# A change to a kernel

A Trainium2 kernel in raw Bass. Each change is traced through the code before it is run; then its result is given, and at the end why.

## The inputs

From the reference program:

~~~python
kernel_name = 'mk_gps_d1_gnn_r8_6ba634'
~~~

The reference program's inputs, by name, type and shape:

~~~text
x: float32 [6250, 256]
src: int32 [200000]
dst: int32 [200000]
L0_gnn_W_l: float32 [256, 256]
L0_gnn_b_l: float32 [256]
L0_gnn_W_r: float32 [256, 256]
L0_gnn_W_ln: float32 [256, 256]
L0_mix_w_qkv: float32 [256, 768]
L0_mix_b_qkv: float32 [768]
L0_mix_kln_g: float32 [32]
L0_mix_kln_b: float32 [32]
L0_mix_vln_g: float32 [32]
L0_mix_vln_b: float32 [32]
L0_mix_w1: float32 [256, 256]
L0_mix_b1: float32 [256]
L0_mix_w2: float32 [256, 256]
L0_mix_b2: float32 [256]
L0_ffn_Wr: float32 [256, 8]
L0_ffn_W1s: float32 [256, 1024]
L0_ffn_b1s: float32 [1024]
L0_ffn_W2s: float32 [1024, 256]
L0_ffn_b2s: float32 [256]
L0_ffn_W1p: float32 [8, 256, 1024]
L0_ffn_b1p: float32 [8, 1024]
L0_ffn_W2p: float32 [8, 1024, 256]
L0_ffn_b2p: float32 [8, 256]
~~~

## The kernel

This version passes the check below. Parts that the changes do not touch are left out, as marked.

~~~python
import concourse.bass as bass
from concourse import mybir
from contextlib import ExitStack
F32 = mybir.dt.float32
I32 = mybir.dt.int32
U32 = mybir.dt.uint32
ALU = mybir.AluOpType
ACT = mybir.ActivationFunctionType
AX = mybir.AxisListType.X
RMAX = bass.bass_isa.ReduceOp.max
IND = bass.IndirectOffsetOnAxis
ds = bass.ds
P = 128
NODES, D = 6250, 256
EDGES = 200000
NT = -(-NODES // P)
NP = NT * P
KD = D // P
U = 8
NG = -(-EDGES // (P * U))
HEADS, HC = 8, 32
NH2 = 2 * HEADS
F = 1024
KF = F // P
E, TOPK = 8, 2
STEPS = NT * TOPK + E
PADROWS = NP + P
SLOTS = (E - 1) * NP + (STEPS - NT) * P
EPS = 1e-5
XCH = 7
RW = D + 2
class Own:
    def __init__(self, eng, sem, ready):
        self.eng, self.sem, self.ready = eng, sem, ready
        self.done = eng.alloc_register("own_done")
        eng.reg_mov(self.done, 0)
    def step(self, ins, constant_wait=False):
        ins.then_inc(self.sem, 1)
        self.eng.reg_add(self.done, self.done, 1)
        if constant_wait:
            self.eng.wait_ge(*self.ready)
        self.eng.wait_ge(self.sem, self.done)
def gps_layer(nc, x, idx, dst, wl, bl, wr, wln, wkv, bkv, wq, bq, kvg, kvb, w1, b1, w2, b2, wrt,
# ... lines 44 to 46 left out
    with ctx:
        def sb(name, shape, dt=F32):
            return ctx.enter_context(nc.sbuf_tensor(name, shape, dt))
        def pb(name, shape):
            return ctx.enter_context(nc.psum_tensor(name, shape, F32))
        def sem(name):
            return ctx.enter_context(nc.semaphore(name))
        xn_d = nc.dram_tensor("xn_d", [NP, D], F32, kind="Internal").ap()
        xf_d = nc.dram_tensor("xf_d", [PADROWS, D], F32, kind="Internal").ap()
        slot_d = nc.dram_tensor("slot_d", [SLOTS, 2], I32, kind="Internal").ap()
# ... lines 57 to 69 left out
        tabf_s = sb("tabf_s", [1, 5, P])
# ... lines 71 to 90 left out
        x_s = region[:, 0:NT * D].rearrange("p (t d) -> p t d", d=D)
        w2p_s = region[:, :].rearrange("p (e j d) -> p e j d", e=E, d=D)
        late = sb("late", [P, NT * RW])
        agg_s = late[:, :].rearrange("p (t d) -> p t d", d=RW)
        dst_s = sb("dst_s", [P, NG * U], I32)
        idx_s = [sb(f"idx_s{h}", [P, U], I32) for h in range(2)]
        ring = [sb(f"ring{h}", [P, U, RW]) for h in range(2)]
        onehot = sb("onehot", [P, U, P])
        tile_i = sb("tile_i", [1, 2 * NG], I32)
        ext_s = onehot[:, 0:4, :].rearrange("p a b -> p (a b)")[:, 0:2 * NG]
        extr_s = onehot[:, 4:8, :].rearrange("p a b -> p (a b)")[:, 0:2 * NG]
        span_s = sb("span_s", [1, 2 * NG], I32)
        w1p_s = [late[:, h * KD * F:(h + 1) * KD * F].rearrange("p (k f) -> p k f", f=F) for h in range(2)]
        b2p_s, xg_s, yg_s = ([late[:, 2 * KD * F + (2 * i + h) * D:][:, 0:D] for h in range(2)] for i in range(3))
        slot_s = [sb(f"slot_s{h}", [P, 2], I32) for h in range(2)]
        b1p_s = [sb(f"b1p_s{h}", [P, KF]) for h in range(2)]
        work = sb("work", [P, 4, 2 * D])
        cen_s, sq_s, kvn_s, kvh_s = (work[:, i, :] for i in range(4))
        hid_s = work[:, 0:2, :].rearrange("p a (b c) -> p (a b) c", c=P)
        t1_s, t2_s, t3_s, t4_s = (work[:, 2 + i // 2, i % 2 * D:(i % 2 + 1) * D] for i in range(4))
        xt_s = sb("xt_s", [P, 4, P])
        xft_s = sb("xft_s", [P, KD, P])
        act_s = sb("act_s", [P, 4, P])
        xnr_s = sb("xnr_s", [P, D])
        mean_s = sb("mean_s", [P, D])
        st_s = sb("st_s", [P, XCH, 6])
        mv_s = sb("mv_s", [P, XCH, 2])
        ve_s = sb("ve_s", [P, NH2])
        sd_s = sb("sd_s", [P, NH2])
# ... lines 120 to 125 left out
        ohp_s = sb("ohp_s", [P, TOPK, E])
        sel_s = sb("sel_s", [P, E])
        base_s = sb("base_s", [P, E])
        rv_s = sb("rv_s", [P, 16])
        posi_s = sb("posi_s", [P, TOPK], I32)
        pay_s = sb("pay_s", [P, TOPK, 2], I32)
        tabi_s = sb("tabi_s", [1, 2, P], I32)
        nti_s = sb("nti_s", [1, 2, E], I32)
        ntf_s = sb("ntf_s", [1, 4, E])
        p_agg = pb("p_agg", [P, 512])
        p_t = pb("p_t", [P, 4, P])
        p_a = pb("p_a", [P, 4, P])
        p_b = pb("p_b", [P, 2, D])
        p_c = pb("p_c", [P, 2, D])
        p_h = [pb(f"p_h{i}", [P, 4, P]) for i in range(2)]
        p_y = pb("p_y", [P, 2, D])
        p_kv = p_a[:, :, :].rearrange("p a b -> p (a b)")
        names = """wts const xin xn xnst aggz ext extr span own_dve
            idx0 idx1 oneh pass_ added used0 used1
            kvx kvt kvtc proj cen sq ssq ve sd rsr kvh kvs kvm at atc bqk bqc m1p m1 c1p c1
            xr xnr mean tm tc sage mix1 relu g1 gnn mix2 x2 ve2 sd2 xf xfst txf xfc lg h gl y o ost
            mx ex sel cnt pay sc tab w2p
            slot0 slot1 w1p0 w1p1 xg0 xg1 yt ytc yh ygl yy yg0 yg1 scat""".split()
        S = {n: sem(f"s_{n}") for n in names}
        s_row = [[sem(f"s_row{h}_{u}") for u in range(U)] for h in range(2)]
        block = ctx.enter_context(nc.Block())
        def rows(ap, t, n=P):
            return ap[ds(t * n, n), :]
        loads = [(id_s[:, :], ident), (triu_s[:, :], triu), (valid_s[:, :], valid), (iota_s[:, :], iota),
                 (tcol_s[:, :], tcol), (eoff_s[:, :], eoff), (dst_s[:, :], dst), (wl_s[:, :, :], wl),
# ... lines 156 to 160 left out
        WTS = 16 * len(loads)
        @block.sync
        def _(sp):
            for c in range(NT // XCH):
                if c:
                    sp.wait_ge(S["xin"], 16 * c)
                sp.dma_start(x_s[:, c * XCH:(c + 1) * XCH, :],
                             x[c * XCH * P:(c + 1) * XCH * P, :].rearrange("(t p) d -> p t d", p=P)
                             ).then_inc(S["xin"], 16)
                if c == 0:
                    for to, of in loads:
                        sp.dma_start(to, of).then_inc(S["wts"], 16)
            sp.wait_ge(S["const"], 3)
            sp.dma_start(xf_d[NP:PADROWS, :], zero_s[:, :]).then_inc(S["xfst"], 16)
            sp.dma_start(out[NP:NP + P // 2, :], zero_s[0:P // 2, :]).then_inc(S["ost"], 16)
            sp.wait_ge(S["xnst"], 16 * (NT // XCH))
            sp.dma_start(w2p_s, w2p.rearrange("e (j p) d -> p e j d", p=P)).then_inc(S["w2p"], 16)
            def load_idx(it):
                for h in range(2):
                    sp.wait_ge(S[f"used{h}"], it + 1)
                    sp.dma_start(idx_s[h][:, :], idx[ds(2 * it + h, 1), :, :].squeeze(0)
                                 ).then_inc(S[f"idx{h}"], 16)
            with sp.Fori(0, NT) as it:
                sp.wait_ge(S["kvt"], it + 1)
                sp.dma_start(xnr_s[:, :], rows(xn_d, it)).then_inc(S["kvx"], 16)
                load_idx(it)
            with sp.Fori(NT, NG // 2) as it:
                load_idx(it)
            with sp.Fori(0, NT) as p:
                sp.wait_ge(S["x2"], p + 1)
                sp.dma_start(xr_s[:, :], rows(x, p)).then_inc(S["xr"], 16)
                sp.dma_start(xnr_s[:, :], rows(xn_d, p)).then_inc(S["xnr"], 16)
                sp.wait_ge(S["xf"], p + 1)
                sp.dma_start(rows(xf_d, p), xf_s[:, :]).then_inc(S["xfst"], 16)
                sp.wait_ge(S["o"], p + 2)
                sp.dma_start(rows(out, p), o_s[:, :]).then_inc(S["ost"], 16)
            sp.wait_ge(S["tab"], 1)
            sp.wait_ge(S["sc"], 16 * (2 * NT + 1))
            with sp.Fori(0, STEPS // 2) as it:
                for h in range(2):
                    s = 2 * it + h
                    e = sp.value_load(tabi_s[0:1, 0, ds(s, 1)], min_val=0, max_val=E - 1)
                    o = sp.value_load(tabi_s[0:1, 1, ds(s, 1)], min_val=0, max_val=SLOTS - P)
                    sp.wait_ge(S["scat"], 16 * s + 16)
                    sp.dma_start(slot_s[h][:, :], slot_d[ds(o, P), :]).then_inc(S[f"slot{h}"], 16)
                    sp.dma_start(w1p_s[h][:, :, :], w1p[ds(e, 1), :, :].squeeze(0).rearrange("(k p) f -> p k f", p=P)
                                 ).then_inc(S[f"w1p{h}"], 16)
                    sp.dma_start(b1p_s[h][:, :], b1p[ds(e, 1), :, :].squeeze(0)).then_inc(S[f"w1p{h}"], 16)
                    sp.dma_start(b2p_s[h][:, :], b2p[ds(e, 1), :].to_broadcast([P, D])).then_inc(S[f"w1p{h}"], 16)
        @block.gpsimd
        def _(pool):
            nc.gpsimd.memset(ones_s[:, :], 1.0).then_inc(S["const"], 1)
            nc.gpsimd.memset(zero_s[:, :], 0.0).then_inc(S["const"], 1)
            nc.gpsimd.memset(ring[0][:, :, D:RW], 1.0)
            nc.gpsimd.memset(ring[1][:, :, D:RW], 1.0).then_inc(S["const"], 1)
            pool.dma_start(slot_d.rearrange("(p c) w -> p (c w)", p=P), slot0.rearrange("(p c) w -> p (c w)", p=P)
                           ).then_inc(S["sc"], 16)
            pool.wait_ge(S["const"], 3)
            for i in (2, 3):
                pool.dma_start(out[NP + i * P // 4:NP + (i + 1) * P // 4, :], zero_s[0:P // 4, :]
                               ).then_inc(S["scat"], 16)
            pool.wait_ge(S["ext"], 1)
            nc.gpsimd.partition_all_reduce(extr_s[:, :], ext_s[:, :], P, RMAX).then_inc(S["extr"], 1)
# ... lines 224 to 228 left out
            with pool.Fori(0, NG // 2) as it:
                for h in range(2):
                    pool.wait_ge(S["const"], 3)
                    pool.wait_ge(S[f"idx{h}"], turn16)
                    pool.wait_ge(S[f"used{h}"], turn)
                    for u in range(U):
                        pool.indirect_dma_start(
                            out=ring[h][:, u, 0:D], out_offset=None, in_=xn_d,
                            in_offset=IND(ap=idx_s[h][:, u:u + 1], axis=0)).then_inc(s_row[h][u], 16)
                pool.reg_add(turn, turn, 1)
                pool.reg_add(turn16, turn16, 16)
            pool.wait_ge(S["sc"], 16)
            pool.reg_mov(turn, 1)
            with pool.Fori(0, NT) as p:
                pool.wait_ge(S["const"], 3)
                pool.wait_ge(S["pay"], turn)
                for k in range(TOPK):
                    pool.indirect_dma_start(out=slot_d, out_offset=IND(ap=posi_s[:, k:k + 1], axis=0),
                                            in_=pay_s[:, k, :], in_offset=None).then_inc(S["sc"], 16)
                pool.reg_add(turn, turn, 1)
            pool.wait_ge(S["xfst"], 16 * NT + 16)
            pool.wait_ge(S["ost"], 16 * NT + 16)
            pool.reg_mov(turn, 1)
            pool.reg_mov(turn16, 16)
            turn2 = pool.alloc_register("turn2")
            pool.reg_mov(turn2, 2)
            done16 = pool.alloc_register("done16")
            pool.reg_mov(done16, 32)
            with pool.Fori(0, STEPS // 2) as it:
                for h in range(2):
                    pool.wait_ge(S["const"], 3)
                    pool.wait_ge(S[f"slot{h}"], turn16)
                    pool.indirect_dma_start(out=xg_s[h][:, :], out_offset=None, in_=xf_d,
                                            in_offset=IND(ap=slot_s[h][:, 0:1], axis=0)).then_inc(S[f"xg{h}"], 16)
                    pool.wait_ge(S["const"], 3)
                    pool.wait_ge(S[f"yg{h}"], turn if h == 0 else turn2)
                    pool.wait_ge(S["scat"], done16)
                    pool.indirect_dma_start(out=out, out_offset=IND(ap=slot_s[h][:, 0:1], axis=0),
                                            in_=yg_s[h][:, :], in_offset=None, compute_op=ALU.add
                                            ).then_inc(S["scat"], 16)
                    pool.reg_add(done16, done16, 16)
                pool.reg_add(turn, turn, 1)
                pool.reg_add(turn2, turn2, 1)
                pool.reg_add(turn16, turn16, 16)
            pool.wait_ge(S["scat"], 16 * STEPS + 32)
        @block.scalar
        def _(act):
            for n in ("kvtc", "sq"):
                act.sem_inc(S[n], 1)
            with act.Fori(0, NT // XCH) as c:
                act.wait_ge(S["ve"], c + 1)
                nc.scalar.activation(sd_s[:, 0:XCH], ve_s[:, 0:XCH], ACT.Sqrt).then_inc(S["sd"], 1)
                act.wait_ge(S["xn"], c + 1)
                act.dma_start(xn_d[ds(c * (XCH * P), XCH * P), :].rearrange("(t p) d -> p t d", p=P),
                              x_s[:, ds(c * XCH, XCH), :]).then_inc(S["xnst"], 16)
            with act.Fori(0, NT) as it:
                act.wait_ge(S["kvt"], it + 2)
                act.wait_ge(S["proj"], it + 1)
                nc.scalar.activation(xt_s[:, 0:2, :], p_t[:, 0:2, :], ACT.Copy).then_inc(S["kvtc"], 1)
                act.wait_ge(S["cen"], it + 2)
                nc.scalar.activation(sq_s[:, :], cen_s[:, :], ACT.Square).then_inc(S["sq"], 1)
                act.wait_ge(S["ve"], NT // XCH + 1 + it)
                nc.scalar.activation(sd_s[:, :], ve_s[:, :], ACT.Sqrt).then_inc(S["sd"], 1)
            act.wait_ge(S["bqk"], 1)
            nc.scalar.activation(c_s[:, 0:2], p_h[1][:, 0, 0:2], ACT.Copy).then_inc(S["bqc"], 1)
            for n in ("tc", "relu", "g1", "xfc", "gl", "ex"):
                act.sem_inc(S[n], 1)
            with act.Fori(0, NT) as p:
                act.wait_ge(S["tm"], p + 1)
                act.wait_ge(S["mix1"], p + 1)
                nc.scalar.activation(xt_s[:, :, :], p_t[:, :, :], ACT.Copy).then_inc(S["tc"], 1)
                act.wait_ge(S["sage"], p + 2)
                act.wait_ge(S["mix2"], p + 1)
# ... lines 302 to 311 left out
                act.wait_ge(S["cnt"], p + 1)
                nc.scalar.activation(xft_s[:, :, :], p_t[:, 0:KD, :], ACT.Copy).then_inc(S["xfc"], 1)
                act.wait_ge(S["mx"], p + 1)
                nc.scalar.activation(rt_s[:, 0, :], p_c[:, 0, 0:E], ACT.Exp, bias=rv_s[:, 1:2],
                                     accum_out=rv_s[:, 2:3]).then_inc(S["ex"], 1)
                act.wait_ge(S["y"], p + 1)
                for j in range(KF):
                    act.wait_ge(S["h"], p * KF + j + 1)
                    nc.scalar.activation(hid_s[:, j, :], p_h[j % 2][:, 0, :], ACT.Gelu,
                                         bias=b1s_s[:, j:j + 1]).then_inc(S["gl"], 1)
            act.sem_inc(S["ytc"], 1)
            act.sem_inc(S["ygl"], 1)
            with act.Fori(0, STEPS // 2) as it:
                for h in range(2):
                    s = 2 * it + h
                    act.wait_ge(S["yt"], s + 1)
                    act.wait_ge(S["yh"], s * KF + 1)
                    nc.scalar.activation(xft_s[:, :, :], p_t[:, 0:KD, :], ACT.Copy).then_inc(S["ytc"], 1)
                    act.wait_ge(S["yy"], s + 1)
                    act.wait_ge(S[f"w1p{h}"], 48 * (it + 1))
                    for j in range(KF):
                        act.wait_ge(S["yh"], s * KF + j + 2)
                        nc.scalar.activation(hid_s[:, j, :], p_h[j % 2][:, 0, :], ACT.Gelu,
                                             bias=b1p_s[h][:, j:j + 1]).then_inc(S["ygl"], 1)
        @block.vector
        def _(dve):
            V = nc.vector
            own = Own(dve, S["own_dve"], (S["const"], 3))
            for n in ("cen", "ssq", "x2", "o", "yg1"):
                dve.sem_inc(S[n], 1)
            V.memset(agg_s[:, :, :], 0.0)
            with dve.Fori(0, NT // XCH) as c:
                dve.wait_ge(S["xin"], 16 * c + 16)
                for j in range(XCH):
                    i = V.bn_stats(st_s[:, j, :], x_s[:, ds(c * XCH + j, 1), :])
                own.step(i, True)
                for j in range(XCH):
                    i = V.bn_aggr(mv_s[:, j, :], st_s[:, j, :])
                own.step(i)
                V.tensor_scalar(ve_s[:, 0:XCH], mv_s[:, :, 1:2].squeeze(2), EPS, None, ALU.add).then_inc(S["ve"], 1)
                dve.wait_ge(S["sd"], c + 1)
                own.step(V.reciprocal(rs_s[:, 0:XCH], sd_s[:, 0:XCH]))
# ... lines 354 to 359 left out
            own.step(V.tensor_reduce(ext_s[:, NG:], dst_s[:, :].rearrange("p (g u) -> p g u", u=U), AX, ALU.min))
            V.tensor_scalar(ext_s[:, NG:], ext_s[:, NG:], -1.0, None, ALU.mult).then_inc(S["ext"], 1)
            dve.wait_ge(S["extr"], 1)
            own.step(V.tensor_copy(tile_i[0:1, 0:NG], extr_s[0:1, 0:NG]))
# ... lines 364 to 370 left out
            dve.wait_ge(S["span"], 1)
            def aggregate(it, h):
                g = 2 * it + h
                hi = dve.value_load(span_s[0:1, ds(g, 1)], min_val=1, max_val=NT)
                lo = dve.value_load(span_s[0:1, ds(g + NG, 1)], min_val=0, max_val=NT - 1)
                with dve.Fori(lo, hi) as t:
                    t = dve.snap(t, min_val=0, max_val=NT - 1)
                    dve.wait_ge(S["pass_"], q)
                    V.scalar_tensor_tensor(
                        out=onehot[:, :, :], in0=dst_s[:, ds(g * U, U)].unsqueeze(2).to_broadcast([P, U, P]),
                        scalar=tcol_s[:, ds(t, 1)], in1=iota_s[:, :].unsqueeze(1).to_broadcast([P, U, P]),
                        op0=ALU.subtract, op1=ALU.is_equal).then_inc(S["oneh"], 1)
                    dve.wait_ge(S["added"], q)
                    dve.reg_add(q, q, 1)
                    dve.wait_ge(S["pass_"], q)
                    a = agg_s[:, ds(t, 1), :]
                    V.tensor_tensor(a, a, p_agg[:, 0:RW].unsqueeze(1), ALU.add).then_inc(S["added"], 1)
            with dve.Fori(0, NT) as it:
                aggregate(it, 0)
# ... lines 390 to 393 left out
                V.tensor_tensor(cen_s[:, :].rearrange("p (g c) -> p g c", c=HC), kv3,
                                hm_s[:, :].unsqueeze(2).to_broadcast([P, NH2, HC]), ALU.subtract).then_inc(S["cen"], 1)
                dve.wait_ge(S["sq"], it + 2)
                V.tensor_reduce(ve_s[:, :], sq_s[:, :].rearrange("p (g c) -> p g c", c=HC), AX, ALU.add
                                ).then_inc(S["ssq"], 1)
                dve.wait_ge(S["ssq"], it + 2)
                V.tensor_scalar(ve_s[:, :], ve_s[:, :], 1.0 / HC, EPS, ALU.mult, ALU.add).then_inc(S["ve"], 1)
                dve.wait_ge(S["sd"], NT // XCH + 1 + it)
                own.step(V.reciprocal(rs_s[:, :], sd_s[:, :]))
# ... lines 403 to 433 left out
            V.tensor_copy(m1_s[:, :, :], p_h[0][:, :, :].rearrange("p (c a) b -> p c (a b)", c=2))
            V.tensor_tensor(c1_s[:, :], p_h[1][:, 1, 0:2], b1_s[:, :], ALU.add).then_inc(S["c1"], 1)
            with dve.Fori(NT, NG // 2) as it:
                for h in range(2):
                    aggregate(it, h)
            with dve.Fori(0, NT) as p:
# ... lines 440 to 451 left out
                own.step(V.tensor_tensor(t4_s[:, :], t3_s[:, :], b2_s[:, :], ALU.add))
                V.tensor_tensor(x2_s[:, :], t2_s[:, :], t4_s[:, :], ALU.add).then_inc(S["x2"], 1)
                dve.wait_ge(S["x2"], p + 2)
                own.step(V.bn_stats(st_s[:, 0, :], x2_s[:, :]), True)
                own.step(V.bn_aggr(mv_s[:, 0, :], st_s[:, 0, :]))
                V.tensor_scalar(ve_s[:, 0:1], mv_s[:, 0, 1:2], EPS, None, ALU.add).then_inc(S["ve2"], 1)
                dve.wait_ge(S["sd2"], p + 1)
                own.step(V.reciprocal(rs_s[:, 0:1], sd_s[:, 0:1]))
# ... lines 460 to 463 left out
                own.step(V.reduce_max(rv_s[:, 0:1], p_c[:, 0, 0:E], AX))
                V.tensor_scalar(rv_s[:, 1:2], rv_s[:, 0:1], -1.0, None, ALU.mult).then_inc(S["mx"], 1)
                dve.wait_ge(S["ex"], p + 2)
                own.step(V.reciprocal(rv_s[:, 3:4], rv_s[:, 2:3]))
# ... lines 468 to 490 left out
                own.step(V.tensor_tensor(t1_s[:, :], p_y[:, 0, :], x2_s[:, :], ALU.add))
                V.tensor_tensor(o_s[:, :], t1_s[:, :], b2s_s[:, :], ALU.add).then_inc(S["o"], 1)
            own.step(V.tensor_tensor(ntf_s[:, 0, :], base_s[0:1, :], eoff_s[0:1, :], ALU.subtract))
            own.step(V.tensor_scalar(nti_s[:, 0, :], ntf_s[:, 0, :], float(P - 1), None, ALU.add))
# ... lines 495 to 501 left out
            for e in range(E - 1):
                end = ntf_s[:, 3, e:e + 1]
                own.step(V.tensor_scalar(tabf_s[:, 2, :], step_no, end, ntf_s[:, 1, e:e + 1], ALU.is_ge, ALU.mult))
                own.step(V.tensor_tensor(tabf_s[:, 1, :], tabf_s[:, 1, :], tabf_s[:, 2, :], ALU.add))
                own.step(V.scalar_tensor_tensor(out=tabf_s[:, 3, :], in0=step_no, scalar=end,
                                                in1=tabf_s[:, 0, :], op0=ALU.is_ge, op1=ALU.add))
                own.step(V.tensor_copy(tabf_s[:, 0, :], tabf_s[:, 3, :]))
            own.step(V.tensor_tensor(tabf_s[:, 2, :], step_no, tabf_s[:, 1, :], ALU.subtract))
            own.step(V.tensor_scalar(tabf_s[:, 2, :], tabf_s[:, 2, :], float(P), None, ALU.mult))
            own.step(V.tensor_copy(tabi_s[:, 0, :], tabf_s[:, 0, :]))
            V.scalar_tensor_tensor(out=tabi_s[:, 1, :], in0=tabf_s[:, 0, :], scalar=float(NP),
                                   in1=tabf_s[:, 2, :], op0=ALU.mult, op1=ALU.add).then_inc(S["tab"], 1)
            with dve.Fori(0, STEPS // 2) as it:
                for h in range(2):
                    s = 2 * it + h
                    gate = slot_s[h][:, 1:2].bitcast(F32)
                    dve.wait_ge(S[f"w1p{h}"], 48 * it + 48)
                    dve.wait_ge(S[f"slot{h}"], 16 * it + 16)
                    own.step(V.tensor_scalar((t1_s, t2_s)[h][:, :], b2p_s[h][:, :], gate, None, ALU.mult))
                    dve.wait_ge(S["yy"], s + 2)
                    dve.wait_ge(S["scat"], 16 * s + 16)
                    V.scalar_tensor_tensor(out=yg_s[h][:, :], in0=p_y[:, 0, :], scalar=gate, in1=(t1_s, t2_s)[h][:, :],
                                           op0=ALU.mult, op1=ALU.add).then_inc(S[f"yg{h}"], 1)
        @block.tensor
        def _(pe):
            mm = nc.tensor.matmul
            pe.wait_ge(S["wts"], WTS)
            pe.wait_ge(S["const"], 3)
            pe.wait_ge(S["span"], 1)
            for n in ("kvt", "proj", "kvs", "pass_", "used0", "used1"):
                pe.sem_inc(S[n], 1)
            q = pe.alloc_register("passes_pe")
            pe.reg_mov(q, 1)
            def aggregate(it, h):
                g = 2 * it + h
                hi = pe.value_load(span_s[0:1, ds(g, 1)], min_val=1, max_val=NT)
# ... lines 538 to 546 left out
                mm(p_c[:, 1, 0:2], id_s[:, :], ring[h][:, 0, D:RW], start=False, stop=False,
                   skip_group_check=True).then_inc(S[f"used{h}"], 1)
            def transpose(to, of):
                return nc.tensor.transpose(to, of, id_s[:, :])
            for bank in (p_b, p_c):
                mm(bank[:, 0, :], zero_s[:, 0:P], zero_s[:, :], start=True, stop=False, skip_group_check=True)
            with pe.Fori(0, NT) as it:
# ... lines 554 to 559 left out
                pe.wait_ge(S["kvtc"], it + 2)
                pe.wait_ge(S["cen"], it + 1)
                for k in range(KD):
                    mm(p_kv, xt_s[:, k, :], wkv_s[:, k, :], start=k == 0, stop=False)
                mm(p_kv, ones_s[0:1, :], bkv_s[:, :], start=False, stop=True).then_inc(S["proj"], 1)
                aggregate(it, 1)
                pe.wait_ge(S["kvh"], it + 1)
# ... lines 567 to 601 left out
            with pe.Fori(0, NT) as p:
# ... lines 603 to 617 left out
                m.then_inc(S["sage"], 1)
                pe.wait_ge(S["gl"], p * KF + 1)
                for j in range(KD):
                    for k in range(KD):
# ... lines 622 to 624 left out
                pe.wait_ge(S["relu"], p + 2)
                pe.wait_ge(S["x2"], p + 1)
                for j in range(KD):
                    m = mm(p_b[:, 0, :], act_s[:, j, :], wln_s[:, j, :], start=j == 0, stop=j == KD - 1)
# ... lines 629 to 641 left out
                m.then_inc(S["lg"], 1)
                def up(j):
                    pe.wait_ge(S["gl"], p * KF + max(j - 1, 0) + 1)
                    for k in range(KD):
                        m = mm(p_h[j % 2][:, 0, :], w1s_s[:, k, j * P:(j + 1) * P], xft_s[:, k, :],
                               start=k == 0, stop=k == KD - 1)
                    m.then_inc(S["h"], 1)
                def down(j):
                    pe.wait_ge(S["gl"], p * KF + j + 2)
                    return mm(p_y[:, 0, :], hid_s[:, j, :], w2s_s[:, j, :], start=j == 0, stop=j == KF - 1)
                up(0)
                up(1)
                for j in range(KF):
                    m = down(j)
                    if j + 2 < KF:
                        up(j + 2)
                m.then_inc(S["y"], 1)
                pe.wait_ge(S["sel"], p + 1)
                mm(p_c[:, 0, E:2 * E], triu_s[:, :], sel_s[:, :], start=True, stop=True)
                mm(p_c[:, 0, 2 * E:3 * E], ones_s[:, :], sel_s[:, :], start=True, stop=True).then_inc(S["cnt"], 1)
            pe.sem_inc(S["yh"], 1)
            pe.sem_inc(S["yy"], 1)
            pe.wait_ge(S["w2p"], 16)
            pe.wait_ge(S["tab"], 1)
            with pe.Fori(0, STEPS // 2) as it:
                for h in range(2):
                    s = 2 * it + h
                    e = pe.value_load(tabi_s[0:1, 0, ds(s, 1)], min_val=0, max_val=E - 1)
                    pe.wait_ge(S[f"xg{h}"], 16 * it + 16)
                    pe.wait_ge(S["ytc"], s + 1)
                    for k in range(KD):
                        m = transpose(p_t[:, k, :], xg_s[h][:, k * P:(k + 1) * P])
                    m.then_inc(S["yt"], 1)
                    pe.wait_ge(S["ytc"], s + 2)
                    pe.wait_ge(S[f"w1p{h}"], 48 * it + 48)
                    pe.wait_ge(S[f"yg{1 - h}"], it + 1)
                    def up(j):
                        pe.wait_ge(S["ygl"], s * KF + max(j - 1, 0) + 1)
                        for k in range(KD):
                            m = mm(p_h[j % 2][:, 0, :], w1p_s[h][:, k, j * P:(j + 1) * P], xft_s[:, k, :],
                                   start=k == 0, stop=k == KD - 1)
                        m.then_inc(S["yh"], 1)
                    def down(j):
                        pe.wait_ge(S["ygl"], s * KF + j + 2)
                        return mm(p_y[:, 0, :], hid_s[:, j, :],
                                  w2p_s[:, ds(e, 1), j, :].squeeze(1), start=j == 0, stop=j == KF - 1)
                    up(0)
                    up(1)
                    for j in range(KF):
                        m = down(j)
                        if j + 2 < KF:
                            up(j + 2)
                    m.then_inc(S["yy"], 1)
_WEIGHTS = ["wl", "bl", "wr", "wln", "wkv", "bkv", "wq", "bq", "kvg", "kvb", "w1", "b1", "w2", "b2", "wrt",
            "w1s", "b1s", "w2s", "b2s", "w1p", "b1p", "w2p", "b2p"]
_CONSTS = ["ident", "triu", "valid", "iota", "tcol", "eoff", "hmask", "slot0"]
def kernel(**inputs):
    import numpy as np
    import concourse.bacc as bacc
    from concourse.bass_utils import run_bass_kernel_spmd as run
    v = {k: np.asarray(a) for k, a in inputs.items()}
    def by_rows(w):
        return w.reshape(w.shape[0] // P, P, -1).transpose(1, 0, 2)
    def column(b):
        return b.reshape(-1, P).T
    def wide(b):
        return np.broadcast_to(b.reshape(1, -1), (P, b.size))
    qkv = v["L0_mix_w_qkv"].reshape(D, HEADS, 3, HC)
# ... lines 710 to 716 left out
    slot0 = np.zeros((SLOTS, 2), np.int32)
# ... lines 718 to 748 left out
    for name in ["x", "idx", "dst"] + _WEIGHTS + _CONSTS:
        arr = np.ascontiguousarray(a[name])
        arrays[f"in_{name}"] = arr
        args[name] = nc.dram_tensor(f"in_{name}", arr.shape, mybir.dt.from_np(arr.dtype), kind="ExternalInput").ap()
    out = nc.dram_tensor("out_rows", (PADROWS, D), F32, kind="ExternalOutput").ap()
# ... lines 754 to 757 left out
~~~

## The check

Each version is built for the chip and then run in the instruction-level simulator with its race detector on. The run must end, and the outputs must be finite and agree with the reference within bounds. A version can fail by a data race, a semaphore race, a deadlock, NaN or inf, wrong values, a read of memory that it has not written, or a refusal by the build. The simulator fills memory that was never written with NaN and refuses most reads of bytes that still belong to an earlier tile. The race detector takes semaphore waits and drains, with what follows from them, as order. Queue order serves between TensorE's matmuls and transposes, except in the row-tile case below; on another engine it does not order a compute instruction's write after an earlier compute instruction's read, whatever the distance. It also counts as data races, when nothing orders them, two engines on one PSUM bank and 32-partition quadrant, reads included; two matmuls from different row tiles of one tiling mode into one bank and quadrant; and two Pool instructions in which different Q7 cores both read or both write the same 16 partitions, the cores being counted from each operand's start partition. A wait on an engine's compute instruction covers its earlier compute instructions. Most reads of SBUF or PSUM bytes last written under another tensor's name are refused, padding included.

## Change 1, to the kernel above

~~~diff
--- before.py
+++ after.py
@@ -24,8 +24,9 @@
 KF = F // P
 E, TOPK = 8, 2
 STEPS = NT * TOPK + E
+AHEAD = 2
 PADROWS = NP + P
-SLOTS = (E - 1) * NP + (STEPS - NT) * P
+SLOTS = (E - 1) * NP + (STEPS + AHEAD - NT) * P
 EPS = 1e-5
 XCH = 7
 RW = D + 2
@@ -101,15 +102,25 @@
         extr_s = onehot[:, 4:8, :].rearrange("p a b -> p (a b)")[:, 0:2 * NG]
         span_s = sb("span_s", [1, 2 * NG], I32)
         w1p_s = [late[:, h * KD * F:(h + 1) * KD * F].rearrange("p (k f) -> p k f", f=F) for h in range(2)]
-        b2p_s, xg_s, yg_s = ([late[:, 2 * KD * F + (2 * i + h) * D:][:, 0:D] for h in range(2)] for i in range(3))
-        slot_s = [sb(f"slot_s{h}", [P, 2], I32) for h in range(2)]
-        b1p_s = [sb(f"b1p_s{h}", [P, KF]) for h in range(2)]
+        after = 2 * KD * F
+        xg_s, yg_s, gb2_s = ([late[:, after + (2 * i + h) * D:][:, 0:D] for h in range(2)] for i in range(3))
+        after += 6 * D
+        b2p_s = late[:, after:after + E * D].rearrange("p (e d) -> p e d", d=D)
+        b1p_s = late[:, after + E * D:after + E * (D + KF)].rearrange("p (e j) -> p e j", j=KF)
+        after += E * (D + KF)
+        slots_s = late[:, after:after + 2 * (STEPS + AHEAD)].bitcast(I32).rearrange("p (s w) -> p s w", w=2)
+        tick_s = late[0:1, after + 2 * (STEPS + AHEAD):][:, 0:KF]
+        gtok_s = [sb(f"gtok_s{h}", [P, 1], I32) for h in range(2)]
+        stok_s = [sb(f"stok_s{h}", [P, 1], I32) for h in range(2)]
+        gate_s = [sb(f"gate_s{h}", [P, 1]) for h in range(2)]
+        b1_h = [sb(f"b1_h{h}", [P, KF]) for h in range(2)]
         work = sb("work", [P, 4, 2 * D])
         cen_s, sq_s, kvn_s, kvh_s = (work[:, i, :] for i in range(4))
         hid_s = work[:, 0:2, :].rearrange("p a (b c) -> p (a b) c", c=P)
         t1_s, t2_s, t3_s, t4_s = (work[:, 2 + i // 2, i % 2 * D:(i % 2 + 1) * D] for i in range(4))
         xt_s = sb("xt_s", [P, 4, P])
         xft_s = sb("xft_s", [P, KD, P])
+        yxt_s = (xft_s[:, :, :], xt_s[:, 0:KD, :])
         act_s = sb("act_s", [P, 4, P])
         xnr_s = sb("xnr_s", [P, D])
         mean_s = sb("mean_s", [P, D])
@@ -129,7 +140,7 @@
         rv_s = sb("rv_s", [P, 16])
         posi_s = sb("posi_s", [P, TOPK], I32)
         pay_s = sb("pay_s", [P, TOPK, 2], I32)
-        tabi_s = sb("tabi_s", [1, 2, P], I32)
+        tabi_s = sb("tabi_s", [1, 3, P], I32)
         nti_s = sb("nti_s", [1, 2, E], I32)
         ntf_s = sb("ntf_s", [1, 4, E])
         p_agg = pb("p_agg", [P, 512])
@@ -140,12 +151,13 @@
         p_h = [pb(f"p_h{i}", [P, 4, P]) for i in range(2)]
         p_y = pb("p_y", [P, 2, D])
         p_kv = p_a[:, :, :].rearrange("p a b -> p (a b)")
+        y_bank = (p_y, p_b)
         names = """wts const xin xn xnst aggz ext extr span own_dve
             idx0 idx1 oneh pass_ added used0 used1
             kvx kvt kvtc proj cen sq ssq ve sd rsr kvh kvs kvm at atc bqk bqc m1p m1 c1p c1
             xr xnr mean tm tc sage mix1 relu g1 gnn mix2 x2 ve2 sd2 xf xfst txf xfc lg h gl y o ost
             mx ex sel cnt pay sc tab w2p
-            slot0 slot1 w1p0 w1p1 xg0 xg1 yt ytc yh ygl yy yg0 yg1 scat""".split()
+            slots bp w1p0 w1p1 gtok0 gtok1 bias0 bias1 xg0 xg1 yt ytc yh ygl yy yg0 yg1 scat""".split()
         S = {n: sem(f"s_{n}") for n in names}
         s_row = [[sem(f"s_row{h}_{u}") for u in range(U)] for h in range(2)]
         block = ctx.enter_context(nc.Block())
@@ -196,17 +208,31 @@
                 sp.dma_start(rows(out, p), o_s[:, :]).then_inc(S["ost"], 16)
             sp.wait_ge(S["tab"], 1)
             sp.wait_ge(S["sc"], 16 * (2 * NT + 1))
+            sp.dma_start(b1p_s, b1p.rearrange("e p j -> p e j")).then_inc(S["bp"], 16)
+            sp.dma_start(b2p_s, b2p.unsqueeze(0).to_broadcast([P, E, D])).then_inc(S["bp"], 16)
+            flag = sp.alloc_register("flag")
+            def load_w1p(h, s):
+                e = sp.value_load(tabi_s[0:1, 0, ds(s, 1)], min_val=0, max_val=E - 1)
+                sp.dma_start(w1p_s[h][:, :, :], w1p[ds(e, 1), :, :].squeeze(0).rearrange("(k p) f -> p k f", p=P)
+                             ).then_inc(S[f"w1p{h}"], 16)
+            for h in range(2):
+                load_w1p(h, h)
+            with sp.Fori(0, STEPS + AHEAD) as s:
+                o = sp.value_load(tabi_s[0:1, 1, ds(s, 1)], min_val=0, max_val=SLOTS - P)
+                sp.dma_start(slots_s[:, ds(s, 1), :].squeeze(1), slot_d[ds(o, P), :]).then_inc(S["slots"], 16)
             with sp.Fori(0, STEPS // 2) as it:
                 for h in range(2):
                     s = 2 * it + h
-                    e = sp.value_load(tabi_s[0:1, 0, ds(s, 1)], min_val=0, max_val=E - 1)
-                    o = sp.value_load(tabi_s[0:1, 1, ds(s, 1)], min_val=0, max_val=SLOTS - P)
-                    sp.wait_ge(S["scat"], 16 * s + 16)
-                    sp.dma_start(slot_s[h][:, :], slot_d[ds(o, P), :]).then_inc(S[f"slot{h}"], 16)
-                    sp.dma_start(w1p_s[h][:, :, :], w1p[ds(e, 1), :, :].squeeze(0).rearrange("(k p) f -> p k f", p=P)
-                                 ).then_inc(S[f"w1p{h}"], 16)
-                    sp.dma_start(b1p_s[h][:, :], b1p[ds(e, 1), :, :].squeeze(0)).then_inc(S[f"w1p{h}"], 16)
-                    sp.dma_start(b2p_s[h][:, :], b2p[ds(e, 1), :].to_broadcast([P, D])).then_inc(S[f"w1p{h}"], 16)
+                    same = sp.value_load(tabi_s[0:1, 2, ds(s + AHEAD, 1)], min_val=0, max_val=1)
+                    sp.reg_mov(flag, same)
+                    with sp.If_lt(flag, 1):
+                        sp.wait_ge(S["yh"], s * KF + KF)
+                        load_w1p(h, s + AHEAD)
+                    with sp.Else():
+                        sp.wait_ge(S["yh"], s * KF + KF)
+                        sp.dma_start(tick_s, w1p[0, 0:1, 0:KF]).then_inc(S[f"w1p{h}"], 16)
+            for h in range(2):
+                sp.wait_ge(S[f"w1p{h}"], 16 * (STEPS // 2 + 1))
         @block.gpsimd
         def _(pool):
             nc.gpsimd.memset(ones_s[:, :], 1.0).then_inc(S["const"], 1)
@@ -248,29 +274,36 @@
                 pool.reg_add(turn, turn, 1)
             pool.wait_ge(S["xfst"], 16 * NT + 16)
             pool.wait_ge(S["ost"], 16 * NT + 16)
-            pool.reg_mov(turn, 1)
-            pool.reg_mov(turn16, 16)
+            def gather(h):
+                pool.indirect_dma_start(out=xg_s[h][:, :], out_offset=None, in_=xf_d,
+                                        in_offset=IND(ap=gtok_s[h][:, 0:1], axis=0)).then_inc(S[f"xg{h}"], 16)
+            for h in range(2):
+                pool.wait_ge(S[f"gtok{h}"], 1)
+                gather(h)
             turn2 = pool.alloc_register("turn2")
             pool.reg_mov(turn2, 2)
+            tile1 = pool.alloc_register("tile1")
+            pool.reg_mov(tile1, 1)
             done16 = pool.alloc_register("done16")
             pool.reg_mov(done16, 32)
             with pool.Fori(0, STEPS // 2) as it:
                 for h in range(2):
                     pool.wait_ge(S["const"], 3)
-                    pool.wait_ge(S[f"slot{h}"], turn16)
-                    pool.indirect_dma_start(out=xg_s[h][:, :], out_offset=None, in_=xf_d,
-                                            in_offset=IND(ap=slot_s[h][:, 0:1], axis=0)).then_inc(S[f"xg{h}"], 16)
+                    pool.wait_ge(S[f"gtok{h}"], turn2)
+                    pool.wait_ge(S["yt"], tile1)
+                    gather(h)
                     pool.wait_ge(S["const"], 3)
-                    pool.wait_ge(S[f"yg{h}"], turn if h == 0 else turn2)
+                    pool.wait_ge(S[f"yg{h}"], turn2)
                     pool.wait_ge(S["scat"], done16)
-                    pool.indirect_dma_start(out=out, out_offset=IND(ap=slot_s[h][:, 0:1], axis=0),
+                    pool.indirect_dma_start(out=out, out_offset=IND(ap=stok_s[h][:, 0:1], axis=0),
                                             in_=yg_s[h][:, :], in_offset=None, compute_op=ALU.add
                                             ).then_inc(S["scat"], 16)
                     pool.reg_add(done16, done16, 16)
-                pool.reg_add(turn, turn, 1)
+                    pool.reg_add(tile1, tile1, 1)
                 pool.reg_add(turn2, turn2, 1)
-                pool.reg_add(turn16, turn16, 16)
             pool.wait_ge(S["scat"], 16 * STEPS + 32)
+            for h in range(2):
+                pool.wait_ge(S[f"xg{h}"], 16 * (STEPS // 2 + 1))
         @block.scalar
         def _(act):
             for n in ("kvtc", "sq"):
@@ -319,25 +352,26 @@
                     act.wait_ge(S["h"], p * KF + j + 1)
                     nc.scalar.activation(hid_s[:, j, :], p_h[j % 2][:, 0, :], ACT.Gelu,
                                          bias=b1s_s[:, j:j + 1]).then_inc(S["gl"], 1)
-            act.sem_inc(S["ytc"], 1)
-            act.sem_inc(S["ygl"], 1)
+            act.sem_inc(S["ygl"], 2)
+            def copy_xt(s, h):
+                act.wait_ge(S["yt"], s + 1)
+                nc.scalar.activation(yxt_s[h], p_t[:, 0:KD, :], ACT.Copy).then_inc(S["ytc"], 1)
+            copy_xt(0, 0)
             with act.Fori(0, STEPS // 2) as it:
                 for h in range(2):
                     s = 2 * it + h
-                    act.wait_ge(S["yt"], s + 1)
-                    act.wait_ge(S["yh"], s * KF + 1)
-                    nc.scalar.activation(xft_s[:, :, :], p_t[:, 0:KD, :], ACT.Copy).then_inc(S["ytc"], 1)
-                    act.wait_ge(S["yy"], s + 1)
-                    act.wait_ge(S[f"w1p{h}"], 48 * (it + 1))
+                    act.wait_ge(S[f"bias{h}"], it + 1)
                     for j in range(KF):
-                        act.wait_ge(S["yh"], s * KF + j + 2)
+                        act.wait_ge(S["yh"], s * KF + j + 1)
                         nc.scalar.activation(hid_s[:, j, :], p_h[j % 2][:, 0, :], ACT.Gelu,
-                                             bias=b1p_s[h][:, j:j + 1]).then_inc(S["ygl"], 1)
+                                             bias=b1_h[h][:, j:j + 1]).then_inc(S["ygl"], 1)
+                        if j == KF // 2:
+                            copy_xt(s + 1, 1 - h)
         @block.vector
         def _(dve):
             V = nc.vector
             own = Own(dve, S["own_dve"], (S["const"], 3))
-            for n in ("cen", "ssq", "x2", "o", "yg1"):
+            for n in ("cen", "ssq", "x2", "o", "yg0", "yg1"):
                 dve.sem_inc(S[n], 1)
             V.memset(agg_s[:, :, :], 0.0)
             with dve.Fori(0, NT // XCH) as c:
@@ -509,19 +543,39 @@
             own.step(V.tensor_tensor(tabf_s[:, 2, :], step_no, tabf_s[:, 1, :], ALU.subtract))
             own.step(V.tensor_scalar(tabf_s[:, 2, :], tabf_s[:, 2, :], float(P), None, ALU.mult))
             own.step(V.tensor_copy(tabi_s[:, 0, :], tabf_s[:, 0, :]))
+            V.tensor_tensor(tabi_s[:, 2, AHEAD:P], tabf_s[:, 0, AHEAD:P], tabf_s[:, 0, 0:P - AHEAD], ALU.is_equal)
             V.scalar_tensor_tensor(out=tabi_s[:, 1, :], in0=tabf_s[:, 0, :], scalar=float(NP),
                                    in1=tabf_s[:, 2, :], op0=ALU.mult, op1=ALU.add).then_inc(S["tab"], 1)
+            def tokens(h, s):
+                V.tensor_copy(gtok_s[h][:, :], slots_s[:, ds(s, 1), 0:1].squeeze(1)).then_inc(S[f"gtok{h}"], 1)
+            def biases(h, s):
+                e = dve.value_load(tabi_s[0:1, 0, ds(s, 1)], min_val=0, max_val=E - 1)
+                own.step(V.tensor_copy(gate_s[h][:, :], slots_s[:, ds(s, 1), 1:2].squeeze(1).bitcast(F32)), True)
+                own.step(V.tensor_scalar(gb2_s[h], b2p_s[:, ds(e, 1), :].squeeze(1), gate_s[h][:, :], None, ALU.mult),
+                         True)
+                V.tensor_copy(b1_h[h][:, :], b1p_s[:, ds(e, 1), :].squeeze(1)).then_inc(S[f"bias{h}"], 1)
+            dve.wait_ge(S["tab"], 1)
+            dve.wait_ge(S["bp"], 32)
+            dve.wait_ge(S["slots"], 16 * (STEPS + AHEAD))
+            for h in range(2):
+                tokens(h, h)
+            for h in range(2):
+                biases(h, h)
             with dve.Fori(0, STEPS // 2) as it:
                 for h in range(2):
                     s = 2 * it + h
-                    gate = slot_s[h][:, 1:2].bitcast(F32)
-                    dve.wait_ge(S[f"w1p{h}"], 48 * it + 48)
-                    dve.wait_ge(S[f"slot{h}"], 16 * it + 16)
-                    own.step(V.tensor_scalar((t1_s, t2_s)[h][:, :], b2p_s[h][:, :], gate, None, ALU.mult))
-                    dve.wait_ge(S["yy"], s + 2)
+                    dve.wait_ge(S["const"], 3)
+                    dve.wait_ge(S[f"xg{h}"], 16 * it + 16)
+                    tokens(h, s + AHEAD)
+                    dve.wait_ge(S["const"], 3)
                     dve.wait_ge(S["scat"], 16 * s + 16)
-                    V.scalar_tensor_tensor(out=yg_s[h][:, :], in0=p_y[:, 0, :], scalar=gate, in1=(t1_s, t2_s)[h][:, :],
+                    own.step(V.tensor_copy(stok_s[h][:, :], slots_s[:, ds(s, 1), 0:1].squeeze(1)))
+                    dve.wait_ge(S["yy"], s + 1)
+                    V.scalar_tensor_tensor(out=yg_s[h][:, :], in0=y_bank[h][:, 0, :], scalar=gate_s[h][:, :], in1=gb2_s[h],
                                            op0=ALU.mult, op1=ALU.add).then_inc(S[f"yg{h}"], 1)
+                    dve.wait_ge(S["const"], 3)
+                    dve.wait_ge(S[f"yg{h}"], it + 2)
+                    biases(h, s + AHEAD)
         @block.tensor
         def _(pe):
             mm = nc.tensor.matmul
@@ -659,39 +713,45 @@
                 pe.wait_ge(S["sel"], p + 1)
                 mm(p_c[:, 0, E:2 * E], triu_s[:, :], sel_s[:, :], start=True, stop=True)
                 mm(p_c[:, 0, 2 * E:3 * E], ones_s[:, :], sel_s[:, :], start=True, stop=True).then_inc(S["cnt"], 1)
-            pe.sem_inc(S["yh"], 1)
-            pe.sem_inc(S["yy"], 1)
             pe.wait_ge(S["w2p"], 16)
             pe.wait_ge(S["tab"], 1)
+            def transposes(s, h, n):
+                pe.wait_ge(S[f"xg{h}"], 16 * n)
+                for k in range(KD):
+                    m = transpose(p_t[:, k, :], xg_s[h][:, k * P:(k + 1) * P])
+                m.then_inc(S["yt"], 1)
+            def up(s, h, j):
+                pe.wait_ge(S["ygl"], s * KF + j + 1)
+                for k in range(KD):
+                    m = mm(p_h[j % 2][:, 0, :], w1p_s[h][:, k, j * P:(j + 1) * P], yxt_s[h][:, k, :],
+                           start=k == 0, stop=k == KD - 1)
+                m.then_inc(S["yh"], 1)
+            def ready(s, h, n):
+                pe.wait_ge(S["ytc"], s + 1)
+                pe.wait_ge(S[f"w1p{h}"], 16 * n)
+            transposes(0, 0, 1)
+            ready(0, 0, 1)
+            up(0, 0, 0)
+            up(0, 0, 1)
             with pe.Fori(0, STEPS // 2) as it:
                 for h in range(2):
                     s = 2 * it + h
                     e = pe.value_load(tabi_s[0:1, 0, ds(s, 1)], min_val=0, max_val=E - 1)
-                    pe.wait_ge(S[f"xg{h}"], 16 * it + 16)
-                    pe.wait_ge(S["ytc"], s + 1)
-                    for k in range(KD):
-                        m = transpose(p_t[:, k, :], xg_s[h][:, k * P:(k + 1) * P])
-                    m.then_inc(S["yt"], 1)
-                    pe.wait_ge(S["ytc"], s + 2)
-                    pe.wait_ge(S[f"w1p{h}"], 48 * it + 48)
-                    pe.wait_ge(S[f"yg{1 - h}"], it + 1)
-                    def up(j):
-                        pe.wait_ge(S["ygl"], s * KF + max(j - 1, 0) + 1)
-                        for k in range(KD):
-                            m = mm(p_h[j % 2][:, 0, :], w1p_s[h][:, k, j * P:(j + 1) * P], xft_s[:, k, :],
-                                   start=k == 0, stop=k == KD - 1)
-                        m.then_inc(S["yh"], 1)
-                    def down(j):
-                        pe.wait_ge(S["ygl"], s * KF + j + 2)
-                        return mm(p_y[:, 0, :], hid_s[:, j, :],
-                                  w2p_s[:, ds(e, 1), j, :].squeeze(1), start=j == 0, stop=j == KF - 1)
-                    up(0)
-                    up(1)
+                    pe.wait_ge(S[f"yg{h}"], it + 1)
                     for j in range(KF):
-                        m = down(j)
+                        pe.wait_ge(S["ygl"], s * KF + j + 3)
+                        m = mm(y_bank[h][:, 0, :], hid_s[:, j, :], w2p_s[:, ds(e, 1), j, :].squeeze(1),
+                               start=j == 0, stop=j == KF - 1)
+                        if j == KF - 1:
+                            m.then_inc(S["yy"], 1)
+                        if j + 2 == KF:
+                            ready(s + 1, 1 - h, it + 1 + h)
                         if j + 2 < KF:
-                            up(j + 2)
-                    m.then_inc(S["yy"], 1)
+                            up(s, h, j + 2)
+                        else:
+                            up(s + 1, 1 - h, j + 2 - KF)
+                        if j == KF // 2 - 1:
+                            transposes(s + 1, 1 - h, it + 1 + h)
 _WEIGHTS = ["wl", "bl", "wr", "wln", "wkv", "bkv", "wq", "bq", "kvg", "kvb", "w1", "b1", "w2", "b2", "wrt",
             "w1s", "b1s", "w2s", "b2s", "w1p", "b1p", "w2p", "b2p"]
 _CONSTS = ["ident", "triu", "valid", "iota", "tcol", "eoff", "hmask", "slot0"]
~~~

### Trace

1. The diff in order:
   - `AHEAD = 2`; `SLOTS` grows by 256 rows.
   - `late` is re-cut into `xg_s`, `yg_s`, `gb2_s`, `b2p_s`, `b1p_s`, `slots_s`, `tick_s`. New small tensors are `gtok_s`, `stok_s`, `gate_s`, `b1_h`. `yxt_s` pairs `xft_s` with `xt_s`.
   - `tabi_s` gains row 2; `y_bank = (p_y, p_b)`; semaphores are renamed.
   - SP: tables and all slots are loaded up front; `w1p` is reloaded only if the expert changes, else a `tick_s` DMA is issued.
   - Pool: gathers run one step of their parity ahead.
   - ACT: `copy_xt` sits mid-step.
   - DVE: row 2 of the table, `tokens`, `biases`, new main loop.
   - PE: the next step's first ups and transposes overlap the downs.

2. Sizes. NT=49, NP=6272, STEPS=106, and `late` holds 49*258=12642 floats. The cuts end at 4096, 5632, 7680+64=7744, 7960, and 7968 for `tick_s`. All fit, and no pieces overlap. Every piece is a view of the one tensor `late`, so names agree. Old `agg_s` users precede `tab`, on which SP, DVE and PE wait.

3. Can the slot offset overrun at s=107? Each token takes at most one slot of expert 7, so experts 0..6 hold at least 6250 rows, at least 49 tiles. The offset is then at most 7*6272+58*128 = SLOTS-P. Row 2 of `tabi_s` is written for columns 2..127 and read at s+2 = 2..107, so columns 0 and 1 are never read. The fill of `slot0` beyond zeros is left out.

4. Slots: 108 DMAs raise `slots` to 1728, and DVE waits `16 * (STEPS + AHEAD)`, the full count. `bp` is 32 for two DMAs, also full. `slot_d` is read only after `sc` 1584.

5. Gathers. Two initial ones use `gtok` 1. In the loop `turn2`=2 needs `tokens(h, s + AHEAD)`, which waits `xg{h}` 16*it+16, so the earlier gather has finished reading `gtok_s[h]`. `xg_s[h]` is overwritten after `yt` >= s+1, the transposes of step s. Last trip, s=105: `transposes(106, 0, 54)` wants `xg0` 864, and 1+53 gathers give 864. The gather for 107 needs `yt` 106, which is reached.

6. Scatter. `stok_s[h]` and `yg_s[h]` are rewritten after `scat` >= 16s+16; scatter s-2 brings it to 32+16(s-1), the same number. The scatters are serial through `done16`. `yg{h}` starts at 1, becomes it+2, and Pool waits `turn2`=it+2.

7. PE against ACT. `ygl` starts at 2. `up(s,h,j)` waits 8s+j+1, which is gelu 8s+j-2 done, the last reader of that `p_h` bank. The down waits 8s+j+3, its own gelu. Gelu (s+1,j) overwrites `hid_s[:, j]` after `up(s+1,j)`; for j=0 that follows down 6 of step s, and for j=1 down 7. PE issues in order and MATMULs complete in program order, as the Trainium skill's TensorE page states, so these hold.

8. Could `copy_xt` deadlock? It follows gelu 4 and wants `yt` s+2. The transposes come after down 3 and `up(s,5)`, needing gelu 3 only. `ready(s+1)` at j=6 sits behind gelu 6, which follows `copy_xt`. No cycle. `p_t` is rewritten after `ready(s)` saw the previous copy. `yxt_s[1-h]` is rewritten after `yh` 8s+5, past all ups of step s-1.

9. Output banks and biases. `y_bank[h]` is written after `yg{h}` >= it+1, the DVE read of step s-2; other work is in other banks. `biases(h, s+2)` runs after `yg{h}` it+2; the `yy` wait before it covers every gelu of step s, so `b1_h`, `gate_s` and `gb2_s` are free.

10. Weights. The reload of `w1p_s[h]` waits `yh` 8s+8, all ups of step s. With equal experts the old contents stay valid. At s=105, `w1p0` and `w1p1` reach 16*54, so `ready(106,0,54)` and SP's final waits are met.

11. The new writes to `tick_s`. Both parities use the one buffer: `sp.dma_start(tick_s, w1p[0, 0:1, 0:KF]).then_inc(S[f"w1p{h}"], 16)`. Take s=2 and s=3 with tiles 2..5 of one expert. The tick of s=2 issues at `yh` >= 24 and raises `w1p0`. The tick of s=3 issues at `yh` >= 32. Does reaching 32 imply that the tick of s=2 landed? Its increment is awaited by `ready(4, 0, 3)`, in PE's step 3 at j=6. But `yh`=32 comes from `up(3,1,7)`, issued in step 3 at j=5, before that wait. The `ready(3, 1, 2)` earlier waits on `w1p1`, that is, the tick of s=1.

12. Is there another path? SP itself waits on `w1p{h}` only after the loop. Ticks of s=1 and s=3 are ordered through `ready(3)`; adjacent ticks are not. The Trainium skill's DMA page says that two DMAs from one engine are not ordered and that only the completion semaphore gives order. So two DMA writes of the same 32 bytes are unordered. Both write the same numbers and nobody reads them, so values do not suffer; the access pair still overlaps.

13. Does the pair occur? About 98 to 105 used tiles over 8 experts, plus the tail clamped to expert 7, give runs far longer than four, so `same` is 1 on consecutive steps. In the tail both of the last trips often take the `Else`.

14. Weighing. Counts, bounds and PSUM turns close, and no cycle appears. What remains is the write-after-write on `tick_s` between adjacent `Else` branches, present on every schedule because no wait joins them. Whether the detector credits one DMA queue with order between two writes is the residual doubt. The forecast is a data race on `tick_s`.

Verdict before the run: it fails with a data race (chance of passing: 36 in 100).

### Result

The version failed with a data race.

~~~text
RaceCondition: Single-core race (core 0)
WRITE(late) without proper synchronization with prior op WRITE(late) that updates s_w1p0 to 32, but this WRITE only waited on s_w1p0 >= 16. Both are SDMA packets (numbered per (queue, engine) ring, over the whole run, in the order their producers registered them): prior is packets on HWDGE queue of SP (qSPDynamicHW) engines 0 (#590 on engine 0); current is packets on HWDGE queue of SP (qSPDynamicHW) engines 0 (#591 on engine 0): same ring (engine 0), but no packet from #590 up to (not including) #591 carries DMB or WB, and a bit on the later packet itself orders nothing before it. Remedy: DMB  [cut]
Prior Instruction I-302 :  SP DMACopy wait:S[s_yh]>=R[SP_tmp_299] out=[dt.float32@late_set+7960:[[12642, 1], [1, 8]]] in=[dt.float32@in_w1p_set:[[8, 1], [1, 8]]] queue=qSPDynamicHW mode=Copy oob_is_err=True cce_op=AluOpType.bypass single_packet=False ant_dge_precooked=True  update:S[s_w1p0]+=16
Current Instruction I-357 :  SP DMACopy wait:S[s_yh]>=R[SP_tmp_354] out=[dt.float32@late_set+7960:[[12642, 1], [1, 8]]] in=[dt.float32@in_w1p_set:[[8, 1], [1, 8]]] queue=qSPDynamicHW mode=Copy oob_is_err=True cce_op=AluOpType.bypass single_packet=False ant_dge_precooked=True  update:S[s_w1p1]+=16
~~~

## Trying a fix

Steps 11 and 12 found this fault. The message shows it one pair earlier: I-302 raises `s_w1p0` to 32, I-357 is known to follow only 16, and both write `late` at offset 7960. A repair must give each parity its own `tick_s` bytes.

~~~diff
--- before.py
+++ after.py
@@ -110,5 +110,5 @@
         after += E * (D + KF)
         slots_s = late[:, after:after + 2 * (STEPS + AHEAD)].bitcast(I32).rearrange("p (s w) -> p s w", w=2)
-        tick_s = late[0:1, after + 2 * (STEPS + AHEAD):][:, 0:KF]
+        tick_s = [late[0:1, after + 2 * (STEPS + AHEAD) + h * KF:][:, 0:KF] for h in range(2)]
         gtok_s = [sb(f"gtok_s{h}", [P, 1], I32) for h in range(2)]
         stok_s = [sb(f"stok_s{h}", [P, 1], I32) for h in range(2)]
@@ -231,5 +231,5 @@
                     with sp.Else():
                         sp.wait_ge(S["yh"], s * KF + KF)
-                        sp.dma_start(tick_s, w1p[0, 0:1, 0:KF]).then_inc(S[f"w1p{h}"], 16)
+                        sp.dma_start(tick_s[h], w1p[0, 0:1, 0:KF]).then_inc(S[f"w1p{h}"], 16)
             for h in range(2):
                 sp.wait_ge(S[f"w1p{h}"], 16 * (STEPS // 2 + 1))
~~~

Adjacent ticks now write 7960..7967 and 7968..7975, inside the 12642 floats of `late`. Two ticks of one parity are ordered: `ready` for step s+2 waits for the full `w1p{h}` count of the tick of s before that step's ups, and SP issues the next tick only after `yh` counts them. Semaphore counts are unchanged. The remaining risk is a second fault that the early stop hid, perhaps at the joins with left-out lines; the other turns close on a recount. Chance of passing: 82 in 100.

The patched version passed the check.

The pass confirms that separate bytes per parity remove the reported overlap and that no second fault stood behind it in the check; the patched version was not run on a chip. The patch cures the race, adds no order, and gives up only eight more floats of `late`. "A repair must give each parity its own `tick_s` bytes" is too strong: an SP wait for the earlier tick's full count would also serve.

## Why change 1 failed

The deciding rule is that a later write in one DMA ring is not ordered after an earlier write; it comes from the message and from the Trainium skill's DMA page. Before the change there was no `tick_s`: each step loaded weights into `w1p_s[h]`, and `sp.wait_ge(S["scat"], 16 * s + 16)` kept loads of one parity apart.

A chip would not be harmed: both DMAs write the same 32 bytes from the same source and the printed code never reads them, so only the checker objects (not run).

The trace in hindsight. The forecast was right. Step 11 decided it, with step 12's rule, and both hold; the pair reported is that of s=0 and s=1. Step 8 is thin: "needing gelu 3 only" leaves out that `transposes` also waits `xg{1-h}`; that gather is issued before the scatter of step s-1 and closes. Steps 3 and 13 lean on left-out table and routing lines, and "often take the `Else`" is a guess. The result settles step 14's doubt: one ring earns no credit between two writes without a barrier between them. The pass of the patched version bears out, for the checker, what steps 5 to 10 say of gathers, biases and banks.

To carry over. When a dummy DMA is added only to raise a semaphore, check its destination too: issues that share a buffer need the earlier one's completion awaited by what gates the later one. A buffer per semaphore serves only where, as here, the issues on one semaphore are already ordered in that way.
